# A change to a kernel

A Trainium2 kernel in raw Bass. Each change is traced through the code before it is run; then its result is given, and at the end why.

## The inputs

From the reference program:

~~~python
kernel_name = 'mk_recurrent_d1_jaxref_r8_1856e0'
~~~

The reference program's inputs, by name, type and shape:

~~~text
L0_attn_x: float32 [2, 1024, 512]
L0_attn_w_qkv: float32 [1536, 512]
L0_attn_b_qkv: float32 [1536]
L0_attn_w_out: float32 [512, 512]
L0_attn_b_out: float32 [512]
L0_ffn_w_gate: float32 [8, 170, 64]
L0_ffn_w_up: float32 [8, 170, 64]
L0_ffn_w_down: float32 [8, 64, 170]
~~~

## The kernel

This version passes the check below. Parts that the changes do not touch are left out, as marked.

~~~python
import concourse.bass as bass
from concourse import mybir
from contextlib import ExitStack
B, S, D, H = 2, 1024, 512, 32
HD = D // H
T = B * S
P = 128
KT = D // P
CH = 512
NCH = T // CH
TT = CH // P
OC = 8
HO, DO = 1366 // OC, D // OC
HID = OC * HO
HT = -(-HID // P)
GRP = HO // 2
EPS = 1e-5
TRIPLES = [(1, 2, 3), (1, 4, 5), (1, 7, 6), (2, 4, 6), (2, 5, 7), (3, 4, 7), (3, 6, 5)]
QH = 4
# ... lines 20 to 23 left out
ROWS_MAX = ROWS_QK + 3
ROWS_ALL = ROWS_MAX + 2
HALF = P // 2
# ... lines 27 to 32 left out
W_BOUND = 2.0 ** 15
W_LARGEST = 2.0 ** 14
A_SCALE = 2.0 ** -7
# ... lines 36 to 54 left out
NQK = 2 * KT
TILES = NQK + TT
LN_STEPS = 4 + 4 + 1 + 4 + 4
NSIG = 3
RING = 6
NWT = 4 * KT
# ... lines 61 to 79 left out
ROWS_AT = 5
# ... lines 81 to 89 left out
NST = len(STEPS)
COLS = [sum(w for _, _, w in blocks) for _, blocks in STEPS]
DIAG = [n for n, (c, blocks) in enumerate(STEPS) if blocks[0][0] >= 4 * c]
ENDS = [max(n for n, st in enumerate(STEPS) if st[0] == c) for c in range(S // CH)]
# ... lines 94 to 100 stand in the diff
KT_EARLY = KT - 1
PIECES = 12
PROJ_BANKS = [4, 5, 7] * 2 + [4, 5, 0, 1, 2, 3, 7, 4, 5, 6]
FCH = [2, 3, 0, 1]
# ... lines 105 to 108 left out
def position(u, i):
    if u == 0:
        at = i - (i > ROWS_AT)
        return at, at % MRING
# ... lines 113 to 153 left out
def program(nc, x, w_qkv, b_qkv, w_out, b_out, w_gate, w_up, w_down, alibi, out):
    f32, bf16, f16, i32 = mybir.dt.float32, mybir.dt.bfloat16, mybir.dt.float16, mybir.dt.int32
    ALU, ACT, AX = mybir.AluOpType, mybir.ActivationFunctionType, mybir.AxisListType
# ... lines 157 to 163 left out
    o_scr = nc.dram_tensor("o_scr", [B, 2, NQ, P, CH], f32, kind="Internal").ap()
    r_scr = nc.dram_tensor("r_scr", [B, 2, NQ, QH, CH], f32, kind="Internal").ap()
# ... lines 166 to 168 left out
    with top:
        def alloc(stack, name, shape, dt):
            return stack.enter_context(nc.sbuf_tensor(name, shape, dt))
        def sem(name):
            return top.enter_context(nc.semaphore(name))
        psum = top.enter_context(nc.psum_tensor("psum", [P, 8, CH], f32))
        banks = [psum[:, i, :] for i in range(8)]
        identf = alloc(top, "identf", [P, P], f32)
# ... lines 177 to 181 left out
        ones = alloc(top, "ones", [P, P], f32)
        primer = alloc(top, "primer", [P, 16], f32)
        wscale = alloc(top, "wscale", [P, 4], f32)
# ... lines 185 to 189 left out
        OW = alloc(top, "OW", [P, 2, KT, D], f16)
# ... lines 191 to 202 left out
        at = [0]
# ... lines 204 to 206 left out
        MG = take(N_MG).bitcast(f16).rearrange("p (t w h) -> p t w h", t=KT, w=2)
        MD = take(N_MD).bitcast(f16).rearrange("p (t d) -> p t d", t=HT)
# ... lines 209 to 213 left out
        NG, ND = 2 * 2 * OC * DO, OC * HO
        GN = shared[0:GRP, 0:NG].rearrange("p (w g j d) -> p w g j d", w=2, g=2, j=OC)
        DN = shared[:, NG:NG + ND].rearrange("p (j d) -> p j d", j=OC)
# ... lines 217 to 219 left out
        one = ExitStack()
# ... lines 221 to 223 left out
        wslot = [(wnat, wroom)[i // 2][:, i % 2 * KT * D:(i % 2 + 1) * KT * D].rearrange("p (t d) -> p t d", t=KT) for i in range(4)]
        NMDN = OC // 2 * ND
        MDn = wnat[:, 0:NMDN // 2].bitcast(bf16).rearrange("p (k i d) -> p k i d", k=OC // 2, i=OC)
        TTs = wnat[:, NMDN // 2:NMDN // 2 + ND].bitcast(bf16).rearrange("p (w j o) -> p w j o", w=2, j=OC)
        dneg = MDn[:, 0]
        gneg = TTs[0:GRP, 1].rearrange("p j o -> p (j o)")[:, 0:NG // 2]
        qk_stage = [alloc(one, f"qk_stage{i}", [P, 2, CH], f16) for i in range(2)]
        rest = [alloc(one, f"rest{i}", [P, CH], f32) for i in range(2)]
        v_stage = [alloc(one, f"v_stage{i}", [P, D], f32) for i in range(2)]
# ... lines 233 to 238 left out
        newton = alloc(one, "newton", [P, 2, TT], f32)
        b_col = alloc(one, "b_col", [P, 3 * KT], f32)
        bs_col = alloc(one, "bs_col", [P, NQK], f32)
        bv_row = alloc(one, "bv_row", [P, D], f32)
# ... lines 243 to 248 stand in the diff
        biased = alloc(one, "biased", [P, 4], f32)
        both = alloc(one, "both", [P, 2], f32)
        inverse = alloc(one, "inverse", [P, 2], f32)
        rounded = alloc(one, "rounded", [P, 2], f32)
# ... lines 253 to 258 left out
        dump = [QKs[i // 2][:, i % 2].rearrange("p h t -> p (h t)").bitcast(bf16) for i in range(4)]
# ... lines 260 to 264 left out
        bo_row = alloc(two, "bo_row", [P, D], f32)
        den = alloc(two, "den", [P, NCH, P], f32)
# ... lines 267 to 288 left out
        x_rows = [probs[j + 1] for j in range(NCH)]
        s_const = sem("s_const")
        x_tile_loaded = [sem(f"x_tile_loaded{i}") for i in range(TT)]
        x_loaded = sem("x_loaded")
        w0_loaded = [sem(f"w0_loaded{i}") for i in range(KT)]
        w_loaded = [sem(f"w_loaded{i}") for i in range(4)]
        ffn_loaded = sem("ffn_loaded")
# ... lines 296 to 300 left out
        xl_done = sem("xl_done")
        x_kept = [sem(f"x_kept{i}") for i in range(2)]
        squared = sem("squared")
        sum_done = sem("sum_done")
# ... lines 305 to 310 stand in the diff
        wl_done = sem("wl_done")
        asum_done = sem("asum_done")
        mean_ready = sem("mean_ready")
# ... lines 314 to 322 left out
        mdt_done = sem("mdt_done")
        md_done = sem("md_done")
        tile_done = sem("tile_done")
        evac_done = sem("evac_done")
# ... lines 327 to 330 left out
        f_filled = sem("f_filled")
# ... lines 332 to 338 left out
        x_rows_loaded = [sem(f"x_rows_loaded{i}") for i in range(NCH)]
# ... lines 340 to 359 left out
        num_loaded = [sem(f"num_loaded{i}") for i in range(NCH)]
        rec_loaded = [sem(f"rec_loaded{i}") for i in range(NCH)]
        num_late = [sem(f"num_late{i}") for i in range(NCH)]
        rec_late = [sem(f"rec_late{i}") for i in range(NCH)]
        tok_loaded = [sem(f"tok_loaded{i}") for i in range(NCH)]
# ... lines 365 to 373 left out
        last_done = sem("last_done")
        fin_stored = sem("fin_stored")
        NTT = 4
# ... lines 377 to 402 stand in the diff
                return og, kt, W16[:, 0, kt, og * D:(og + 1) * D], W16[:, 1, kt, og * D:(og + 1) * D]
            return og, kt, OW[:, 0, kt, :], OW[:, 1, kt, :]
        def stack_uses(t):
            return (t // SLOTS + 1) * NLOAD * 16
# ... lines 407 to 418 stand in the diff
            def next_x(c):
                sp.wait_ge(xt_done, c * KT)
                sp.dma_start(xin[:], xf[c * CH:(c + 1) * CH, :].rearrange("(t p) d -> p t d", p=P)).then_inc(x_loaded, 16)
# ... lines 422 to 448 left out
            def store_gated(j, t):
                n = j * TT + t
                sp.wait_ge(f_evac, j * FTILES + 2 * HT + t + 1)
                rows = slice(FCH[j] * CH + t * P, FCH[j] * CH + (t + 1) * P)
                sp.dma_start(g_scr[rows, :], g_stage[n % 2]).then_inc(g_stored[n % 2], 16)
                sp.wait_ge(y_done, n + 1)
                sp.dma_start(y_scr[rows, :], y_stage[n % 2]).then_inc(y_stored[n % 2], 16)
            def x_again(j):
                c = FCH[j]
                sp.wait_ge(f_filled, (j - 2) * FTILES + 2 * HT)
                sp.wait_ge(x_kept[c], 16)
# ... lines 460 to 477 stand in the diff
                if c < 2:
                    sp.wait_ge(xl_done, c * KT + KT)
                    sp.dma_start(x_scr[c], X16[c][:].rearrange("p a k t -> p (a k t)")).then_inc(x_kept[c], 16)
                store_qkv(c)
                if c + 2 < NCH:
                    next_x(c + 2)
            sp.wait_ge(c_stored, 16)
            for i in range(2):
                sp.wait_ge(qk_stored[i], 16 + NCH * KT * 16)
                sp.wait_ge(v_stored[i], 16 + NCH * TT // 2 * 16)
# ... lines 488 to 492 left out
            sp.wait_ge(mg_done, OC)
# ... lines 494 to 497 left out
            def denominators(c, k0, k1):
                src = o_scr[c // 2, c % 2].rearrange("q (h x d) t -> x d (q h) t", x=2, d=HD)[1, 0]
                sp.dma_start(den[32 * k0:32 * k1, c, :], src[8 * k0:8 * k1].rearrange("n (a t) -> n a t", t=P)).then_inc(den_loaded, 16)
# ... lines 501 to 503 left out
            def reciprocals(c, k0, k1, signal):
                for kt in range(k0, k1):
                    src = r_scr[c // 2, c % 2, 2 * kt:2 * kt + 2].rearrange("u h t -> (u h) t").unsqueeze(1)
                    sp.dma_start(rec_of[c][kt], src.to_broadcast([2 * QH, HD, CH])).then_inc(signal, 16)
            def sums(c, k0, k1, signal):
                for kt in range(k0, k1):
                    src = o_scr[c // 2, c % 2, 2 * kt:2 * kt + 2].rearrange("u (h x d) t -> x (u h) d t", x=2, d=HD)
# ... lines 511 to 595 left out
        def _(pool):
# ... lines 597 to 612 left out
            for u in range(2):
                rows = slice(u * HALF, (u + 1) * HALF)
# ... lines 615 to 639 left out
            for c in range(2):
                pool.wait_ge(num_loaded[c], KT * 16)
                pool.wait_ge(rec_loaded[c], KT * 16)
                for kt in range(KT):
                    nc.gpsimd.tensor_tensor(num[c][:, kt, :], num[c][:, kt, :], rec_of[c][kt], ALU.mult).then_inc(att_done, 1)
# ... lines 645 to 651 left out
        def _(act):
# ... lines 653 to 655 left out
            def split_x(c, kt):
                if c >= 2 and kt == 0:
                    act.wait_ge(x_kept[c % 2], 16)
                act.wait_ge(xt_done, c * KT + kt + 1)
                nc.scalar.activation(X16[c % 2][:, 0, kt, :], banks[(SIDE_X[c] + kt) % 2], ACT.Identity, scale=X_SCALE).then_inc(xh_done, 1)
            def high_weight(n):
                og, kt, hi, _ = weight(n)
                act.wait_ge(scale_ready, og + 1)
                act.wait_ge(wt_done, n + 1)
                src = wt_bank(n) if n < 2 * KT else banks[SIDE_W[n] % 2]
# ... lines 666 to 672 stand in the diff
                src = banks[(SIDE_TERN + n) % 2].bitcast(bf16)[:, 0:OC * (GRP + 1)].rearrange("p (j g o) -> p j g o", g=2, o=GRP + 1)
                nc.scalar.activation(TTs[:, w, jq * (OC // 2):(jq + 1) * (OC // 2), :].rearrange("p j (g o) -> p j g o", g=2),
                                     src[:, :, :, 0:GRP], ACT.Identity).then_inc(tt_copied, 1)
            def place_down(i):
                for k in range(OC):
                    j, sign = OCT[k][i]
                    rows = slice(DO * (k % 2), DO * (k % 2 + 1))
                    nc.scalar.mul(MDn[rows, k // 2, i, :], dtern[rows, j, :], sign).then_inc(mdn_act, 1)
            def copy_down(m):
                rows = hidden_rows(m)
                act.wait_ge(mdt_done, m + 1)
                nc.scalar.activation(MD[0:rows, m, :], banks[(SIDE_DOWN + m) % 2][0:rows].bitcast(bf16)[:, 0:D], ACT.Identity).then_inc(md_done, 1)
            def sizes():
                act.wait_ge(ffn_loaded, 6 * 16)
                act.wait_ge(asum_done, 1)
                for w in range(2):
                    nc.scalar.activation(gtern[:, w].rearrange("p g j d -> p (g j d)"), GN[:, w].rearrange("p g j d -> p (g j d)"), ACT.Abs,
                                         accum_out=asum[0:GRP, w:w + 1]).then_inc(asum_done, 1)
                nc.scalar.activation(dtern[0:DO].rearrange("p j d -> p (j d)"), DN[0:DO].rearrange("p j d -> p (j d)"), ACT.Abs,
                                     accum_out=asum[0:DO, 2:3]).then_inc(asum_done, 1)
            def evacuate(c, m):
                act.wait_ge(tile_done, c * TILES + m + 1)
                act.wait_ge(q3_done, c * NQK + m + 1)
                nc.scalar.activation(rest[m % 2][:], ring_bank(c * TILES + m), ACT.Identity, bias=bs_col[:, m:m + 1], scale=QK_SCALE).then_inc(q1_done, 1)
# ... lines 697 to 718 stand in the diff
                    if c < 2 and 2 - c <= m < 2 - c + KT:
                        high_weight((2 + c) * KT + m - 2 + c)
                    if c == 2 and 1 <= m <= NTT:
                        copy_ternary(m - 1)
                    if c == 2 and m == NTT + 1:
                        act.wait_ge(tern_dn, 1)
                    if c == 2 and m > NTT:
# ... lines 726 to 744 stand in the diff
                act.wait_ge(pv_done, t * NST + n + 1)
                if t == 0 and pair == 0 and 1 <= n <= NCH:
                    act.wait_ge(y_done, n * TT)
                nc.scalar.activation(probs[n % PSLOTS][:, 2 * pair:2 * pair + 2, 0:COLS[n]], s_bank[pair][:, :, 0:COLS[n]],
# ... lines 749 to 753 left out
            def tangent(j, p):
# ... lines 755 to 762 left out
                if j * FSIG + t >= NSIG:
                    if t < NSIG:
                        act.wait_ge(f_evac, j * FTILES - NSIG + t + 1)
                    elif t < HT + NSIG:
# ... lines 767 to 769 left out
                nc.scalar.activation(hid[t % NSIG][0:n], f_bank(tile)[0:n], ACT.Tanh, scale=scale[0:n, 0:1]).then_inc(f_sig, 1)
            def high(j, t):
                n = hidden_rows(t)
# ... lines 773 to 778 stand in the diff
                    exponential(t, n, pair)
                    if pair == 1 and n == LAG - 2 and t > 0:
                        copy_out(t - 1, 1, ENDS[1])
# ... lines 782 to 793 left out
        def _(dve):
            scaled = [0]
            meant = [0]
            def link(ins, signal, count):
                count[0] += 1
                ins.then_inc(signal, 1)
                dve.wait_ge(signal, count[0])
            def normalise_x(c, stage):
                base = c * LN_STEPS
                if stage == 0:
                    if c:
                        dve.wait_ge(x_loaded, c * 16)
                    for t in range(TT):
                        if c == 0:
                            dve.wait_ge(x_tile_loaded[t], 16)
                        nc.vector.bn_stats(stats[:, t, :], xin[:, t, :]).then_inc(ln_step, 1)
                if stage == 1:
                    dve.wait_ge(ln_step, base + 4)
                    for t in range(TT):
                        nc.vector.bn_aggr(moments[:, t, :], stats[:, t, :]).then_inc(ln_step, 1)
                if stage == 2:
                    dve.wait_ge(ln_step, base + 8)
                    nc.vector.tensor_scalar(var_eps[:], moments[:, :, 1], EPS, None, ALU.add).then_inc(ln_step, 1)
                if stage == 3:
                    dve.wait_ge(std_done, c + 1)
                    nc.vector.reciprocal(rstd0[:], std[:]).then_inc(ln_step, 1)
                    dve.wait_ge(ln_step, base + 10)
                    nc.vector.tensor_tensor(newton[:, 0], var_eps[:], rstd0[:], ALU.mult).then_inc(ln_step, 1)
                    dve.wait_ge(ln_step, base + 11)
                    nc.vector.scalar_tensor_tensor(out=newton[:, 1], in0=newton[:, 0], scalar=-0.5, in1=rstd0[:],
                                                   op0=ALU.mult, op1=ALU.mult).then_inc(ln_step, 1)
                    dve.wait_ge(ln_step, base + 12)
                    nc.vector.scalar_tensor_tensor(out=rstd[:], in0=newton[:, 1], scalar=1.5, in1=rstd0[:],
                                                   op0=ALU.add, op1=ALU.mult).then_inc(ln_step, 1)
                if stage == 4:
                    dve.wait_ge(ln_step, base + 13)
                    for t in range(TT):
                        nc.vector.tensor_scalar(xin[:, t, :], xin[:, t, :], moments[:, t, 0:1], rstd[:, t:t + 1],
                                                ALU.subtract, ALU.mult).then_inc(ln_step, 1)
            def split_x(c, kt):
                dve.wait_ge(xh_done, c * KT + kt + 1)
                nc.vector.scalar_tensor_tensor(out=X16[c % 2][:, 1, kt, :], in0=banks[(SIDE_X[c] + kt) % 2], scalar=X_SCALE, in1=X16[c % 2][:, 0, kt, :],
                                               op0=ALU.mult, op1=ALU.subtract).then_inc(xl_done, 1)
            def low_weight(n):
                og, kt, hi, lo = weight(n)
                dve.wait_ge(wh_done, n + 1)
                src = wt_bank(n) if n < 2 * KT else banks[SIDE_W[n] % 2]
# ... lines 841 to 849 stand in the diff
                nc.vector.tensor_scalar(wscale[:, one].bitcast(i32), biased[:, one].bitcast(i32), EXPONENT, None, ALU.bitwise_and).then_inc(scale_ready, 1)
            def inverse_of(n, factor, out, signal):
                one = slice(n, n + 1)
# ... lines 853 to 865 stand in the diff
                inverse_of(0, 1.0 / INV_SCALE, exp_scale, (c_ready, 1))
            def value_scales():
                scale_of(2)
                dve.wait_ge(scale_ready, 3)
                link(nc.vector.tensor_scalar(bvs_row[:], bv_row[:], wscale[:, 2:3], X_SCALE, ALU.mult, ALU.mult), scale_step, scaled)
            def out_scales():
                scale_of(3)
                dve.wait_ge(scale_ready, 4)
                link(nc.vector.tensor_scalar(rounded[:, 1:2], wscale[:, 2:3], A_SCALE, None, ALU.mult), scale_step, scaled)
                link(nc.vector.tensor_tensor(both[:, 1:2], rounded[:, 1:2], wscale[:, 3:4], ALU.mult), scale_step, scaled)
                inverse_of(1, 1.0, out_scale, (scale_step, 1))
                scaled[0] += 1
            def ffn_scales():
                dve.wait_ge(mean_ready, 1)
                nc.vector.tensor_scalar(mean[:], banks[SIDE_MEAN % 2][:, 0:3], 1.0 / (OC * HO * DO), None, ALU.mult).then_inc(mean_read, 1)
                dve.wait_ge(mean_read, 1)
                nc.vector.tensor_scalar(half[:], mean[:], 0.5, None, ALU.mult)
                nc.vector.tensor_scalar(gate_half[:], mean[:, 0:1], 0.5 / X_SCALE, None, ALU.mult)
                link(nc.vector.tensor_tensor(gu_scale[:], mean[:, 0:1], mean[:, 1:2], ALU.mult), mean_step, meant)
                nc.vector.tensor_scalar(down_half[:], gu_scale[:], mean[:, 2:3], 0.5 / (X_SCALE * X_SCALE * H_SCALE), ALU.mult, ALU.mult).then_inc(mean_read, 1)
                link(nc.vector.tensor_scalar(nhalf[:], mean[:], -0.5, None, ALU.mult), mean_step, meant)
                dve.wait_ge(mean_read, 2)
                dve.wait_ge(scale_step, scaled[0])
                nc.vector.tensor_tensor(fin_scale[:], out_scale[:], down_half[:], ALU.mult).then_inc(fin_ready, 1)
# ... lines 890 to 901 left out
            def place_gate_up(k):
                for i in range(OC):
                    j, sign = OCT[k][i]
                    rows = slice(DO * (i % 2), DO * (i % 2 + 1))
                    last = nc.vector.tensor_scalar(MG[rows, i // 2, :, k * HO:(k + 1) * HO], TTs[rows, :, j, :], sign, None, ALU.mult)
                last.then_inc(mg_done, 1)
            def place_down(i):
                for k in range(OC):
                    j, sign = OCT[k][i]
                    rows = slice(DO * (k % 2), DO * (k % 2 + 1))
                    nc.vector.tensor_scalar(MDn[rows, k // 2, i, :], dtern[rows, j, :], sign, None, ALU.mult).then_inc(mdn_dve, 1)
            def third(c, m):
                dve.wait_ge(q1_done, c * NQK + m + 1)
                dve.wait_ge(qk_stored[m % 2], c * (KT * 16) + m // 2 * 16 + 16)
                nc.vector.tensor_copy(qk_stage[m % 2][:, 0, :], rest[m % 2][:]).then_inc(evac_done, 1)
            def values(c, t):
                dve.wait_ge(tile_done, c * TILES + NQK + t + 1)
                dve.wait_ge(v_stored[t % 2], c * (TT // 2 * 16) + t // 2 * 16 + 16)
                nc.vector.tensor_tensor(v_stage[t % 2][:].rearrange("p (q d h) -> p q h d", q=NQ, h=QH),
                                        ring_bank(c * TILES + NQK + t).rearrange("p (q h d) -> p q h d", q=NQ, h=QH),
                                        bvs_row[:].rearrange("p (q h d) -> p q h d", q=NQ, h=QH), ALU.add).then_inc(evac_done, 1)
# ... lines 923 to 942 stand in the diff
                    if c < 2 and 2 - c <= m < 2 - c + KT:
                        low_weight((2 + c) * KT + m - 2 + c)
                    if c == 1 and m == 6:
# ... lines 946 to 965 stand in the diff
                at, bank = position(t, i)
                s = t % 2
                dve.wait_ge(max_filled, at + 1)
                if i == ROWS_AT:
                    dve.wait_ge(m_stacked, t * 32)
                    nc.vector.tensor_copy(mrows[:], m_bank[bank][0:2 * QH * KB, 0:P // 2].bitcast(f16)).then_inc(max_read, 1)
# ... lines 972 to 974 left out
                if masked_tile(qb, k0, keys):
                    dve.wait_ge(s_const, CONSTS)
                    dve.wait_ge(max_read, at - 1 + MRING)
                    for hh in range(n):
                        cols = slice(hh * keys, (hh + 1) * keys)
                        last = nc.vector.tensor_tensor_reduce(out=mshown[at % 2][:, cols], in0=m_bank[bank][:, cols], in1=ahead[:, CH - keys:], scale=1.0,
                                                              scalar=LOWEST, op0=ALU.add, op1=ALU.max, accum_out=dst[:, hh, :])
                    last.then_inc(max_read, 1)
# ... lines 983 to 985 left out
            def parts(t):
# ... lines 987 to 993 left out
                nc.vector.tensor_scalar(high, found, -1.0 / M_SCALE, None, ALU.mult).then_inc(max_step, 1)
# ... lines 995 to 1026 left out
            def invert(c, k0, k1, loads):
                dve.wait_ge(den_loaded, loads * 16)
                rows = den[32 * k0:32 * k1, c, :]
# ... lines 1030 to 1085 left out
            for n in range(11, NCH * TT):
                finish(n)
        @block.tensor
        def _(pe):
            def side(k):
                if k >= 2:
                    pe.wait_ge(*SIDES[k - 2])
                return banks[k % 2]
            def transpose_x(c, kt):
                if kt == 0:
                    pe.wait_ge(ln_step, (c + 1) * LN_STEPS)
                bank = side(SIDE_X[c] + kt)
# ... lines 1098 to 1108 stand in the diff
                else:
                    bank = wt_bank(n)
                    if n > KT:
                        pe.wait_ge(wl_done, n - KT)
                for t in range(TT):
                    last = nc.tensor.transpose(bank[:, t * P:(t + 1) * P], wslot[og][:, t, kt * P:(kt + 1) * P], identf[:])
# ... lines 1115 to 1143 stand in the diff
                last.then_inc(tile_done, 1)
            def value(c, t):
                tok, cols = slice(t * P, (t + 1) * P), slice(2 * D, 3 * D)
                bank = ring_bank(c * TILES + NQK + t)
                if c == 0 and t == 0:
                    pe.wait_ge(wl_done, 3 * KT)
                free(c * TILES + NQK + t)
                for kt in range(KT):
                    nc.tensor.matmul(bank, X16[c % 2][:, 0, kt, tok], W16[:, 0, kt, cols], start=(kt == 0), stop=False)
                    nc.tensor.matmul(bank, X16[c % 2][:, 0, kt, tok], W16[:, 1, kt, cols], start=False, stop=False)
                    last = nc.tensor.matmul(bank, X16[c % 2][:, 1, kt, tok], W16[:, 0, kt, cols], start=False, stop=(kt == KT - 1))
                last.then_inc(tile_done, 1)
            def transpose_ternary(n):
                if n == 0:
                    pe.wait_ge(tern_gu, 2)
                w, jq = divmod(n, 2)
                dst = side(SIDE_TERN + n).bitcast(bf16)
                for jj in range(OC // 2):
                    for g in range(2):
                        at = (jj * 2 + g) * (GRP + 1)
                        for r in range(2):
                            last = nc.tensor.transpose(dst[DO * r:DO * (r + 1), at:at + GRP],
                                                       gtern[:, w, g, jq * (OC // 2) + jj, :], identb[0:GRP, 0:GRP])
                last.then_inc(tt_done, 1)
            mdn = MDn.rearrange("p k i d -> p k (i d)")
            def transpose_down(m):
                if m == 0:
                    pe.wait_ge(mdn_act, ACT_DOWN * OC)
                    pe.wait_ge(mdn_dve, (OC - ACT_DOWN) * OC)
                dst = side(SIDE_DOWN + m).bitcast(bf16)
                for k in range(OC // 2):
# ... lines 1175 to 1193 stand in the diff
                        transpose_weight((2 + c) * KT + m - 2 + c)
                    if c == 1 and m == 6:
                        pe.wait_ge(asum_done, 4)
                        nc.tensor.matmul(side(SIDE_MEAN)[:, 0:3], ones[:], asum[:], start=True, stop=True).then_inc(mean_ready, 1)
                    if c == 2 and 1 <= m <= NTT:
# ... lines 1199 to 1201 left out
                for t in range(TT):
                    value(c, t)
                    if c + 1 == NCH:
                        transpose_down(NQK - 1 + t)
                    elif t == 0:
                        transpose_x(c + 1, 0)
                        transpose_x(c + 1, 1)
                    elif t < TT - 1:
                        transpose_x(c + 1, t + 1)
            def fill_max(t, i):
                at, bank = position(t, i)
                s = t % SLOTS
                if i == 0:
                    if t == 0:
                        pe.wait_ge(q_ones, SLOTS * 2 * 16)
                        pe.wait_ge(evac_done, NCH * TILES)
                    pe.wait_ge(stacked[s], stack_uses(t))
                pe.wait_ge(max_read, at + 1)
# ... lines 1220 to 1227 left out
                rows = slice(u * HALF, u * HALF + ROWS_MAX)
                tile = m_bank[bank][:, 0:n * keys].rearrange("p (n k) -> p n k", n=n)
                for hh in range(n):
                    last = nc.tensor.matmul(tile[:, hh, :], Qs[s][rows, pair + hh, qb * P:(qb + 1) * P], Ks[s][rows, pair + hh, k0:k0 + keys],
                                            start=(hh == 0), stop=(hh == n - 1))
                last.then_inc(max_filled, 1)
            def scores(t, n, pair):
# ... lines 1235 to 1241 left out
                for kb, at, cols in blocks:
                    for u in range(2):
                        rows = slice(u * HALF, u * HALF + ROWS_ALL)
                        last = nc.tensor.matmul(s_bank[pair][:, u, at:at + cols], Ks[s][rows, pair, kb * P:(kb + 1) * P],
                                                Qs[s][rows, pair, (c + 1) * CH - cols:(c + 1) * CH], start=(at == 0), stop=n not in DIAG)
                if n in DIAG:
                    apart = max(blocks[-1][1] // P, 1)
                    for r in range(2):
                        for u in range(2):
                            half = slice(u * HALF, (u + 1) * HALF)
                            squares = s_bank[pair][:, u, :].rearrange("p (a q) -> p a q", q=P)[:, 0:(len(blocks) - 1) * apart + 1:apart, r * HALF:(r + 1) * HALF]
                            last = nc.tensor.matmul(squares, causal[half, r], unit[half, 0, 0:HALF].unsqueeze(1).to_broadcast([HALF, len(blocks), HALF]),
                                                    start=False, stop=(r == 1))
                last.then_inc(s_filled, 1)
            def products(t, n):
# ... lines 1257 to 1263 left out
                for kb, at, cols in blocks:
                    for h in range(QH):
                        last = nc.tensor.matmul(pv_bank[32 * h:32 * h + 32, CH - cols:CH], Vs[s][:, kb, h::QH],
                                                probs[n % PSLOTS][:, h, at:at + cols], start=(kb == 0), stop=(kb == 4 * c + 3))
                last.then_inc(pv_done, 1)
            def ffn(j, p):
                tile = j * FTILES + p
                bank = f_bank(tile)
# ... lines 1272 to 1278 stand in the diff
                    t, w = divmod(p, 2)
                    n = hidden_rows(t)
                    if p == 0 and j >= 2:
                        pe.wait_ge(x_back[j % 2], 16)
                    if j == 0:
                        pe.wait_ge(mg_done, (t * P + n - 1) // HO + 1)
                    for kt in range(KT):
                        wt = MG[:, kt, w, t * P:t * P + n]
                        nc.tensor.matmul(bank[0:n], wt, X16[j % 2][:, 0, kt, :], start=(kt == 0), stop=False)
                        last = nc.tensor.matmul(bank[0:n], wt, X16[j % 2][:, 1, kt, :], start=False, stop=(kt == KT - 1))
                else:
                    t = p - 2 * HT
                    tok = slice(t * P, (t + 1) * P)
                    if j == 0 and t == 0:
                        pe.wait_ge(md_done, HT)
                    for k in range(HT):
# ... lines 1295 to 1298 left out
                        last = nc.tensor.matmul(bank, HLs[0:n, k, tok], MD[0:n, k, :], start=False, stop=(k == HT - 1))
                last.then_inc(f_filled, 1)
            def project(n, k0, k1):
                c, t = divmod(n, TT)
                tok, bank = slice(t * P, (t + 1) * P), banks[PROJ_BANKS[n]]
# ... lines 1304 to 1316 left out
                for kt in range(k0, k1):
# ... lines 1318 to 1321 left out
                    last = nc.tensor.matmul(bank, low[:, kt, tok], OW[:, 0, kt, :], start=False, stop=(kt == KT - 1))
# ... lines 1323 to 1360 left out
~~~

## The check

Each version is built for the chip and then run in the instruction-level simulator with its race detector on. The run must end, and the outputs must be finite and agree with the reference within bounds. A version can fail by a data race, a semaphore race, a deadlock, NaN or inf, wrong values, a read of memory that it has not written, or a refusal by the build. The simulator fills memory that was never written with NaN and refuses most reads of bytes that still belong to an earlier tile. The race detector takes semaphore waits and drains, with what follows from them, as order. Queue order serves between TensorE's matmuls and transposes, except in the row-tile case below; on another engine it does not order a compute instruction's write after an earlier compute instruction's read, whatever the distance. It also counts as data races, when nothing orders them, two engines on one PSUM bank and 32-partition quadrant, reads included; two matmuls from different row tiles of one tiling mode into one bank and quadrant; and two Pool instructions in which different Q7 cores both read or both write the same 16 partitions, the cores being counted from each operand's start partition. A wait on an engine's compute instruction covers its earlier compute instructions. Most reads of SBUF or PSUM bytes last written under another tensor's name are refused, padding included.

## Change 1, to the kernel above

~~~diff
--- before.py
+++ after.py
@@ -94,7 +94,7 @@
 LEAD = 11
 LAG = 3
 PSLOTS = 5
-CONSTS = 15
+IDENTITY, CONSTS = 8, 15
 SUMS_AT, INVERT_AT = NQ + 1, NQ + 2
 RECIPROCALS_AT = [NQ + 3, NQ + 4]
 TOKENS_AT = [NQ + 4, NQ + 5]
@@ -243,6 +243,7 @@
         bvs_row = alloc(one, "bvs_row", [P, D], f32)
         wsum = alloc(one, "wsum", [P, 10], f32)
         bsquares = alloc(one, "bsquares", [P, 3 * KT], f32)
+        total = alloc(one, "total", [P, 4], f32)
         bound = alloc(one, "bound", [P, 4], f32)
         root = alloc(one, "root", [P, 4], f32)
         halved = alloc(one, "halved", [P, 4], f32)
@@ -305,6 +306,7 @@
         scale_step = sem("scale_step")
         scale_ready = sem("scale_ready")
         c_ready = sem("c_ready")
+        bias_ready = sem("bias_ready")
         c_stored = sem("c_stored")
         wt_done = sem("wt_done")
         wh_done = sem("wh_done")
@@ -377,26 +379,27 @@
         ACT_DOWN = 6
         NLOAD = 2 * (2 * 3 + 1) + 1
         MSTEP = 3
-        LN_AT = [2, 3, 4, 5, 6]
-        ROOT_AT = 4
+        LN_AT = [[2, 3, 4, 5, 6], [2, 3, 4, 5, 6], [1, 2, 2, 3, 4]]
+        ROOT_AT = [4, 4, 2]
         s_bank = [psum[:, 0:2, :], psum[:, 2:4, :]]
         m_bank = [banks[4], banks[5], banks[7]]
         pv_bank = banks[6]
-        f_banks = [banks[i] for i in (6, 0, 2, 1, 3)]
+        f_banks = [banks[i] for i in (6, 1, 2, 0, 3)]
         def f_bank(tile):
             return f_banks[tile % FRING]
         def ring_bank(g):
-            return banks[2 + (g + 3) % RING]
+            return banks[(7, 5, 6, 2, 3, 4)[g % RING]]
         def wt_bank(n):
             return banks[(2, 3, 4, 5, 6, 2, 3, 4)[n]]
-        SIDES = [(xl_done, kt + 1) for kt in range(KT)] + [(scale_ready, 3)] + [(wl_done, n + 1) for n in range(2 * KT, 3 * KT)]
+        SIDES = [(xl_done, kt + 1) for kt in range(KT)] + [(scale_ready, 2), (scale_ready, 3)] + [(wl_done, n + 1) for n in range(2 * KT, 3 * KT)]
         SIDES += [(xl_done, KT + kt + 1) for kt in range(KT)] + [(scale_ready, 4)] + [(wl_done, n + 1) for n in range(3 * KT, NWT)]
         SIDES += [(mean_read, 1)] + [(xl_done, 2 * KT + kt + 1) for kt in range(KT)] + [(tt_copied, n + 1) for n in range(NTT)]
         SIDES += [(xl_done, 3 * KT + kt + 1) for kt in range(KT)] + [(md_done, m + 1) for m in range(HT)]
-        SIDE_X = [0, 9, 19, 27]
-        SIDE_SUM = {2: 4, 3: 13}
-        SIDE_W = {n: (5 if n < 3 * KT else 14 - KT) + n - 2 * KT for n in range(2 * KT, NWT)}
-        SIDE_MEAN, SIDE_TERN, SIDE_DOWN = 18, 23, 31
+        SIDE_X = [0, 10, 20, 28]
+        SIDE_SUM = {1: 4, 2: 5, 3: 14}
+        SIDE_W = {n: (6 if n < 3 * KT else 15 - KT) + n - 2 * KT for n in range(2 * KT, NWT)}
+        SIDE_MEAN, SIDE_TERN, SIDE_DOWN = 19, 24, 32
+        SQUARES = [(0, KT + 1), (KT + 1, KT + 3), (KT + 3, KT + 5), (KT + 5, KT + 6)]
         def weight(n):
             og, kt = divmod(n, KT)
             if og < 3:
@@ -407,12 +410,24 @@
         block = top.enter_context(nc.Block())
         @block.sync
         def _(sp):
+            def load_gated(m):
+                if m < 4:
+                    w, g = divmod(m, 2)
+                    src = (w_gate, w_up)[w][:, g * GRP:(g + 1) * GRP, :].rearrange("j p d -> p j d")
+                    sp.dma_start(GN[:, w, g], src).then_inc(ffn_loaded, 16)
+                elif m < 6:
+                    rows = slice(DO * (m - 4), DO * (m - 3))
+                    sp.dma_start(DN[rows], w_down.rearrange("j o d -> o j d")).then_inc(ffn_loaded, 16)
+                elif m == 6:
+                    sp.dma_start(wslot[3], w_out.rearrange("(t p) d -> p t d", p=P)).then_inc(w_loaded[3], 16)
             def store_qkv(c):
                 for m in range(NQK):
                     scr = q_scr if m < KT else k_scr
                     sp.wait_ge(q3_done, c * NQK + m + 1 + 2)
                     sp.dma_start(scr[c // 2, :, (m % KT) * P:(m % KT + 1) * P, c % 2 * CH:(c % 2 + 1) * CH].rearrange("r p t -> p r t"),
                                  qk_stage[m % 2][:]).then_inc(qk_stored[m % 2], 16)
+                    if c == 0:
+                        load_gated(m)
                 for t in range(TT):
                     sp.wait_ge(evac_done, c * TILES + NQK + t + 1)
                     sp.dma_start(v_scr[c * CH + t * P:c * CH + (t + 1) * P, :], v_stage[t % 2][:]).then_inc(v_stored[t % 2], 16)
@@ -460,18 +475,11 @@
                 sp.dma_start(X16[c][:].rearrange("p a k t -> p (a k t)"), x_scr[c]).then_inc(x_back[c], 16)
             for t in range(TT):
                 sp.dma_start(xin[:, t, :], xf[t * P:(t + 1) * P, :]).then_inc(x_tile_loaded[t], 16)
-            for kt in range(KT):
-                sp.dma_start(wslot[0][:, :, kt * P:(kt + 1) * P], w_qkv[0:D, kt * P:(kt + 1) * P].rearrange("(t p) d -> p t d", p=P)
-                             ).then_inc(w0_loaded[kt], 16)
+            for t in range(TT):
+                sp.dma_start(wslot[0][:, t, :], w_qkv[t * P:(t + 1) * P, :]).then_inc(w0_loaded[t], 16)
             for og in range(1, 3):
                 sp.dma_start(wslot[og], w_qkv[og * D:(og + 1) * D, :].rearrange("(t p) d -> p t d", p=P)).then_inc(w_loaded[og], 16)
             next_x(1)
-            for w, src in enumerate((w_gate, w_up)):
-                for g in range(2):
-                    sp.dma_start(GN[:, w, g], src[:, g * GRP:(g + 1) * GRP, :].rearrange("j p d -> p j d")).then_inc(ffn_loaded, 16)
-            for r in range(2):
-                sp.dma_start(DN[DO * r:DO * (r + 1)], w_down.rearrange("j o d -> o j d")).then_inc(ffn_loaded, 16)
-            sp.dma_start(wslot[3], w_out.rearrange("(t p) d -> p t d", p=P)).then_inc(w_loaded[3], 16)
             sp.wait_ge(c_ready, 1)
             sp.dma_start(c_scr.rearrange("r p t -> (r p t)").rearrange("(a t) -> a t", a=P), c_rows[:]).then_inc(c_stored, 16)
             for c in range(NCH):
@@ -666,7 +674,7 @@
                 nc.scalar.activation(hi, src, ACT.Identity, scale=wscale[:, og:og + 1]).then_inc(wh_done, 1)
             def squares(og):
                 act.wait_ge(w_loaded[og], 16)
-                nc.scalar.activation(dump[og], wslot[og].rearrange("p t d -> p (t d)"), ACT.Square, accum_out=wsum[:, 3 + og:4 + og]).then_inc(squared, 1)
+                nc.scalar.activation(dump[og], wslot[og].rearrange("p t d -> p (t d)"), ACT.Square, accum_out=wsum[:, SQUARES[og][0]:SQUARES[og][0] + 1]).then_inc(squared, 1)
             def copy_ternary(n):
                 w, jq = divmod(n, 2)
                 act.wait_ge(tt_done, n + 1)
@@ -697,22 +705,19 @@
             root_of(0)
             for kt in range(KT):
                 act.wait_ge(w0_loaded[kt], 16)
-                nc.scalar.activation(dump[0][:, kt * D:(kt + 1) * D].rearrange("p (t d) -> p t d", t=KT), wslot[0][:, :, kt * P:(kt + 1) * P], ACT.Square,
-                                     accum_out=wsum[:, kt:kt + 1]).then_inc(squared, 1)
+                nc.scalar.activation(dump[0][:, kt * D:(kt + 1) * D], wslot[0][:, kt, :], ACT.Square, accum_out=wsum[:, kt:kt + 1]).then_inc(squared, 1)
             act.wait_ge(bias_loaded, 32)
             for i in range(3):
-                nc.scalar.activation(bsquares[:, i * KT:(i + 1) * KT], b_col[:, i * KT:(i + 1) * KT], ACT.Square, accum_out=wsum[:, 7 + i:8 + i]).then_inc(squared, 1)
-            split_x(0, 0)
-            split_x(0, 1)
+                at = SQUARES[i][1] - 1
+                nc.scalar.activation(bsquares[:, i * KT:(i + 1) * KT], b_col[:, i * KT:(i + 1) * KT], ACT.Square, accum_out=wsum[:, at:at + 1]).then_inc(squared, 1)
             for kt in range(KT):
                 high_weight(kt)
-                if kt < 2:
-                    split_x(0, 2 + kt)
+                split_x(0, kt)
             squares(1)
             for kt in range(KT):
                 high_weight(KT + kt)
             squares(2)
-            act.wait_ge(c_ready, 2)
+            act.wait_ge(bias_ready, 2)
             for c in range(NCH):
                 for m in range(NQK):
                     evacuate(c, m)
@@ -726,19 +731,19 @@
                         place_down(m - NTT - 1)
                     if c == 3 and m >= 2:
                         copy_down(m - 2)
-                    if m == ROOT_AT and c + 1 < NCH:
+                    if c + 1 < NCH and m == ROOT_AT[c]:
                         root_of(c + 1)
                 if c == 0:
                     squares(3)
                 for t in range(TT):
                     if c + 1 < NCH:
                         split_x(c + 1, t)
-                    if c == 2 and t < ACT_DOWN - 3:
-                        place_down(3 + t)
                     if c == 3:
                         copy_down(6 + t)
                 if c == 0:
                     sizes()
+                for i in range(3, ACT_DOWN if c == 2 else 3):
+                    place_down(i)
             copy_down(HT - 1)
             def exponential(t, n, pair):
                 act.wait_ge(s_filled, t * (2 * NST) + 2 * n + pair + 1)
@@ -773,6 +778,7 @@
                 act.wait_ge(f_evac, j * FTILES + 2 * t + 2)
                 nc.scalar.activation(HHs[0:n, t, :], hid[t % NSIG][0:n], ACT.Identity).then_inc(hh_done, 1)
             act.wait_ge(mean_read, 2)
+            act.wait_ge(c_ready, 2)
             for w in ORDER:
                 if w[0] == "scores":
                     t, n, pair = w[1:]
@@ -841,9 +847,10 @@
                 nc.vector.scalar_tensor_tensor(out=lo, in0=src, scalar=wscale[:, og:og + 1], in1=hi, op0=ALU.mult, op1=ALU.subtract).then_inc(wl_done, 1)
             def scale_of(og):
                 dve.wait_ge(sum_done, og + 1)
-                src = banks[7] if og < 2 else banks[SIDE_SUM[og] % 2]
+                src = banks[SIDE_SUM[og] % 2] if og else banks[7]
                 one = slice(og, og + 1)
-                link(nc.vector.tensor_scalar(bound[:, one], src[:, one], W_BOUND ** -2, W_LARGEST ** -2, ALU.mult, ALU.max), scale_step, scaled)
+                link(nc.vector.tensor_reduce(total[:, one], src[:, 0:SQUARES[og][1] - SQUARES[og][0]], AX.X, ALU.add), scale_step, scaled)
+                link(nc.vector.tensor_scalar(bound[:, one], total[:, one], W_BOUND ** -2, W_LARGEST ** -2, ALU.mult, ALU.max), scale_step, scaled)
                 link(nc.vector.reciprocal(root[:, one], bound[:, one]), scale_step, scaled)
                 link(nc.vector.tensor_scalar(halved[:, one].bitcast(i32), root[:, one].bitcast(i32), 1, None, ALU.logical_shift_right), scale_step, scaled)
                 link(nc.vector.tensor_scalar(biased[:, one].bitcast(i32), halved[:, one].bitcast(i32), HALF_BIAS, None, ALU.add), scale_step, scaled)
@@ -853,13 +860,12 @@
                 link(nc.vector.reciprocal(inverse[:, one], both[:, one]), scale_step, scaled)
                 link(nc.vector.tensor_scalar(rounded[:, one], inverse[:, one], ROUND_UP * factor, None, ALU.mult), scale_step, scaled)
                 nc.vector.tensor_scalar(out[:].bitcast(i32), rounded[:, one].bitcast(i32), EXPONENT, None, ALU.bitwise_and).then_inc(*signal)
-            def query_key_scales():
-                for i in range(2):
-                    if i:
-                        scale_of(1)
-                    dve.wait_ge(scale_ready, i + 1)
-                    link(nc.vector.tensor_scalar(bs_col[:, KT * i:KT * (i + 1)], b_col[:, KT * i:KT * (i + 1)], wscale[:, i:i + 1], A_SCALE,
-                                                 ALU.mult, ALU.mult), scale_step, scaled)
+            def bias_scales(i):
+                scale_of(i)
+                dve.wait_ge(scale_ready, i + 1)
+                nc.vector.tensor_scalar(bs_col[:, KT * i:KT * (i + 1)], b_col[:, KT * i:KT * (i + 1)], wscale[:, i:i + 1], A_SCALE,
+                                        ALU.mult, ALU.mult).then_inc(bias_ready, 1)
+            def score_scales():
                 link(nc.vector.tensor_scalar(rounded[:, 1:2], wscale[:, 0:1], A_SCALE * A_SCALE, None, ALU.mult), scale_step, scaled)
                 link(nc.vector.tensor_tensor(both[:, 0:1], rounded[:, 1:2], wscale[:, 1:2], ALU.mult), scale_step, scaled)
                 nc.vector.tensor_scalar(c_rows[:], ones[:, 0:c_rows.shape[-1]], both[:, 0:1], None, ALU.mult).then_inc(c_ready, 1)
@@ -923,20 +929,18 @@
             nc.vector.memset(asum[:], 0.0).then_inc(asum_done, 1)
             for stage in range(5):
                 normalise_x(0, stage)
-            scale_of(0)
-            split_x(0, 0)
-            split_x(0, 1)
+            bias_scales(0)
             for kt in range(KT):
                 low_weight(kt)
-                if kt < 2:
-                    split_x(0, 2 + kt)
-            query_key_scales()
+                split_x(0, kt)
+            bias_scales(1)
             for kt in range(KT):
                 low_weight(KT + kt)
+            score_scales()
             for c in range(NCH):
                 for m in range(NQK):
                     third(c, m)
-                    if c == 0 and m == 1:
+                    if c == 0 and m == 2:
                         value_scales()
                     if c == 1 and m == 0:
                         out_scales()
@@ -946,20 +950,24 @@
                         ffn_scales()
                     if c == 2 and m == 0:
                         ternary_down()
-                    if c == 2 and m in (1, 2):
-                        place_down(OC - 3 + m)
-                    if c == 2 and m == NTT + 1:
+                    if c == 2 and m in (3, 5):
+                        place_down(OC - 2 + m // 5)
+                    if c == 2 and m == 6:
                         dve.wait_ge(tt_copied, NTT)
-                    if c == 2 and m > NTT:
-                        place_gate_up(m - NTT - 1)
-                    if c == 3 and m < OC - 3:
-                        place_gate_up(3 + m)
-                    if c + 1 < NCH and m in LN_AT:
-                        normalise_x(c + 1, LN_AT.index(m))
+                    if c == 2 and m >= 6:
+                        place_gate_up(m - 6)
+                    if c == 3 and m < OC - 2:
+                        place_gate_up(2 + m)
+                    if c + 1 < NCH:
+                        for stage in range(5):
+                            if LN_AT[c][stage] == m:
+                                normalise_x(c + 1, stage)
                 for t in range(TT):
                     values(c, t)
-                    if c + 1 < NCH:
-                        split_x(c + 1, t)
+                    if c + 1 < NCH and t == 0:
+                        split_x(c + 1, 0)
+                    if c + 1 < NCH and t < TT - 1:
+                        split_x(c + 1, t + 1)
                     if c == 1 and t < 2:
                         ternary_gate_up(t)
             def read_max(t, i):
@@ -1098,11 +1106,16 @@
                 for t in range(TT):
                     last = nc.tensor.transpose(bank[:, t * P:(t + 1) * P], xin[:, t, kt * P:(kt + 1) * P], identf[:])
                 last.then_inc(xt_done, 1)
+            def first_weights():
+                for t in range(TT):
+                    pe.wait_ge(w0_loaded[t], 16)
+                    for kt in range(KT):
+                        last = nc.tensor.transpose(wt_bank(kt)[:, t * P:(t + 1) * P], wslot[0][:, t, kt * P:(kt + 1) * P], identf[:])
+                        if t == TT - 1:
+                            last.then_inc(wt_done, 1)
             def transpose_weight(n):
                 og, kt, _, _ = weight(n)
-                if og == 0:
-                    pe.wait_ge(w0_loaded[kt], 16)
-                elif kt == 0:
+                if kt == 0:
                     pe.wait_ge(w_loaded[og], 16)
                 if n >= 2 * KT:
                     bank = side(SIDE_W[n])
@@ -1115,29 +1128,28 @@
                 last.then_inc(wt_done, 1)
             def sum_squares(og):
                 pe.wait_ge(squared, 7 + og)
-                if og == 1:
-                    pe.wait_ge(scale_ready, 1)
-                bank = banks[7] if og < 2 else side(SIDE_SUM[og])
-                columns = [(0, 1, 2, 3, 7), (4, 8), (5, 9), (6,)][og]
-                for i in columns:
-                    last = nc.tensor.matmul(bank[:, og:og + 1], ones[:], wsum[:, i:i + 1], start=(i == columns[0]), stop=(i == columns[-1]))
-                last.then_inc(sum_done, 1)
+                bank = side(SIDE_SUM[og]) if og else banks[7]
+                c0, c1 = SQUARES[og]
+                nc.tensor.matmul(bank[:, 0:c1 - c0], ones[:], wsum[:, c0:c1], start=True, stop=True).then_inc(sum_done, 1)
             def free(g):
                 if g >= RING:
                     pe.wait_ge(evac_done, g - RING + 1)
-                elif g == 2:
-                    pe.wait_ge(scale_ready, 2)
+                elif g == 0:
+                    pe.wait_ge(scale_ready, 1)
                 else:
-                    pe.wait_ge(wl_done, (4, 5, 0, 6, 7, 8)[g])
+                    pe.wait_ge(wl_done, KT - 1 + g)
             def query_key(c, m):
                 cols = slice(m * P, (m + 1) * P)
                 bank = ring_bank(c * TILES + m)
-                if m == 0:
+                if m == 0 and c:
                     pe.wait_ge(xl_done, (c + 1) * KT)
                 if c == 0 and m == KT:
                     pe.wait_ge(wl_done, 2 * KT)
                 free(c * TILES + m)
                 for kt in range(KT):
+                    if c == 0 and m == 0:
+                        pe.wait_ge(wl_done, kt + 1)
+                        pe.wait_ge(xl_done, kt + 1)
                     nc.tensor.matmul(bank, W16[:, 0, kt, cols], X16[c % 2][:, 0, kt, :], start=(kt == 0), stop=False)
                     nc.tensor.matmul(bank, W16[:, 0, kt, cols], X16[c % 2][:, 1, kt, :], start=False, stop=False)
                     last = nc.tensor.matmul(bank, W16[:, 1, kt, cols], X16[c % 2][:, 0, kt, :], start=False, stop=(kt == KT - 1))
@@ -1175,19 +1187,22 @@
                     last = nc.tensor.transpose(dst[0:hidden_rows(m), k * P:(k + 1) * P],
                                                mdn[:, k, m * P:m * P + hidden_rows(m)], identb[:])
                 last.then_inc(mdt_done, 1)
-            pe.wait_ge(s_const, CONSTS)
-            for kt in range(KT):
-                transpose_weight(kt)
+            pe.wait_ge(s_const, IDENTITY)
+            first_weights()
             sum_squares(0)
             for kt in range(KT):
                 transpose_x(0, kt)
-            for kt in range(KT):
-                transpose_weight(KT + kt)
             for c in range(NCH):
                 for m in range(NQK):
                     query_key(c, m)
+                    if c == 0 and m == 0:
+                        pe.wait_ge(s_const, CONSTS)
+                        sum_squares(1)
                     if c == 0 and m < 2:
-                        sum_squares(1 + m)
+                        transpose_weight(KT + 2 * m)
+                        transpose_weight(KT + 2 * m + 1)
+                    if c == 0 and m == 2:
+                        sum_squares(2)
                     if c == 1 and m == 0:
                         sum_squares(3)
                     if c < 2 and 2 - c <= m < 2 - c + KT:
@@ -1272,7 +1287,7 @@
                 if tile >= FRING:
                     pe.wait_ge(f_evac, tile - FRING + 1)
                 elif tile in (0, 2, 4):
-                    pe.wait_ge(evac_done, NCH * TILES - (4, 0, 2, 0, 1)[tile])
+                    pe.wait_ge(evac_done, NCH * TILES - (3, 0, 2, 0, 1)[tile])
                 else:
                     pe.wait_ge(md_done, HT - 1 + (tile == 3))
                 if p < 2 * HT:
~~~

### Trace

1. The diff, in order.
- Adds `IDENTITY = 8` (`s_const`), buffer `total` and semaphore `bias_ready`.
- `LN_AT` and `ROOT_AT` become per chunk.
- `f_banks` swaps banks 0 and 1; `ring_bank` is renumbered; `SIDES` gains an entry, and the `SIDE_*` indices shift.
- `SQUARES` relays out `wsum`.
- SP: gate, up, down and out loads move into `store_qkv(0)`; `w0_loaded` goes by row tile.
- ACT: square columns, `split_x` order, the wait on `bias_ready`, `c_ready` later, `place_down(3..5)` later.
- DVE: `total` reduction, `bias_scales`/`score_scales`, new loop placements.
- PE: `first_weights`, one-matmul sums, `free`, interleaved transposes, FFN threshold.

2. `wsum` columns. SQUARES is (0,5), (5,7), (7,9), (9,10). ACT writes 0..3 and bias columns 4, 6, 8 (`SQUARES[i][1] - 1`), which makes `squared` 7. `squares(1)`, `(2)`, `(3)` write 5, 7, 9 at counts 8, 9, 10. `pe.wait_ge(squared, 7 + og)` therefore covers each range, and all ten columns have a writer.

3. The sum lands in 5, 2, 2 or 1 PSUM columns. `tensor_reduce` reads exactly `src[:, 0:n]` in fp32 into `total[:, one]`, and `link` waits before `bound` reads it. VectorE may read PSUM and reduce along the free axis. Each group is one matmul with start and stop, so no written-bits carry over. The earlier code added the same columns by accumulation, so the value agrees up to rounding.

4. Side slots: 0-3 x0, 4 sum1, 5 sum2, 6-9 weights 8..11, 10-13 x1, 14 sum3, 15-18 weights 12..15, 19 mean, 20-23 x2, 24-27 ternary, 28-31 x3, 32-42 down. `SIDE_W[8]` = 6, `SIDE_W[11]` = 9, `SIDE_W[12]` = 15-4+4 = 15. Slot 4 waits `xl_done` 3, slot 5 `xl_done` 4, slot 6 `scale_ready` 2, slot 7 `scale_ready` 3. Slot 14 waits SIDES[12] = `xl_done` 7, slot 19 `wl_done` 15, slot 32 `xl_done` 15. Each wait names the last reader of that bank, and PE uses the slots in order. `scale_of(1)`, `(2)`, `(3)` read banks 0, 1, 0, which match.

5. Do ring banks collide with startup tenants? Tiles 0..5 use 7, 5, 6, 2, 3, 4. Bank 7 held sum 0: `scale_ready` 1. Banks 5, 6, 2, 3, 4 held weights 3..7: `wl_done` 4, 5, 6, 7, 8, which is `KT - 1 + g`. `low_weight` follows `wh_done`, so ACT's read is covered too. Weights 5, 6, 7 reuse banks 2, 3, 4 after `wl_done` 1, 2, 3; weight 4 takes fresh bank 6. Every startup reuse is ordered.

6. `first_weights`. Trip t=0 waits `w0_loaded[0]` and writes columns 0..127 of banks 2..5; t=3 finishes banks 2..5 with `wt_done` 1..4. The Trainium skill's TensorE page says MATMULs complete in program order, so count 1 means bank 2 is complete. ACT then reads bank 2. The square reads `wslot[0][:, kt, :]` under `w0_loaded[kt]`, the same row tile the DMA wrote.

7. Startup cycle? PE: weights 0-3, sum 0, `transpose_x(0, 0..1)`, then side 2 needs `xl_done` 1. ACT does `high_weight(0)`, `split_x(0,0)`; DVE does `bias_scales(0)` from sum 0, `low_weight(0)`, `split_x(0,0)`. This moves. `query_key(0,0)` waits, per kt, for `wl_done` and `xl_done` kt+1, both made before DVE asks for sum 1. `sum_squares(1)` follows, with `squared` 8 available from ACT. Weights 4,5 come next, then tile 1 (needs `wl_done` 4), then weights 6,7. Tile 2 needs `wl_done` 5, within reach. SP's `c_ready` 1 comes after `low_weight(7)`, which needs no evacuation. No cycle.

8. m=2 of chunk 0: ACT `evacuate(0,2)`, then `high_weight(8)` needs `scale_ready` 3. DVE runs `third(0,2)`, then `value_scales()`, before `low_weight(8)`; sum 2 is issued after tile 2 and before weight 8. That closes.

9. Biases: `bias_scales` reads `b_col` after `sum_done`, which follows ACT's `bias_loaded` wait. ACT evacuates after `bias_ready` 2, covering all eight columns. `exp_scale` is read only after the moved `c_ready` 2 wait in the printed code. `score_scales` links `rounded` and `both` before reading each.

10. `s_const` 8: `first_weights` reads `identf`, and sum 0 reads `ones`, before the 15 count. The instructions that increment `s_const`, and their order, are left out, so the printed lines cannot settle whether count 8 covers both. DVE's `ones` read for `c_rows` follows sum 1, which is after the 15 wait.

11. Moved loads: m=0..3 gate/up with (w,g) = (0,0), (0,1), (1,0), (1,1); m=4,5 down at rows 0:64 and 64:128; m=6 out. That is six `ffn_loaded` increments, and the 96 wait is in `sizes()` after chunk 0. `squares(3)` needs the m=6 load, whose store waits `q3_done` 9; ACT has evacuated m=7 by then. No wait turns back.

12. Layer norm: for c=2 DVE runs stage 0 at m=1, stages 1 and 2 at m=2, stage 3 at m=3, stage 4 at m=4. ACT's root at m=2 needs stage 2, which needs only `third(2,2)` from ACT, already fed. `x_loaded` 48 comes from `next_x(3)`, issued after chunk 1's stores. Stage waits on `ln_step` and the reload of `xin` order the reused statistics.

13. Chunk turn: PE issues x transposes 0,1 after value 0, 2 after value 1, 3 after value 2. DVE splits 0,1 after value 0, then 2, 3. Transpose 1 of chunk 1 waits side 9's `wl_done` 12; for chunk 2 `mean_read` 1; for chunk 3 `tt_copied` 4. All are earlier work, so split 1 before `values(c,1)` does not block.

14. Placements: DVE `place_down` m=3 gives 8-2+0 = 6, m=5 gives 7; ACT does 0..2 and 3..5. PE wants 48 and 16, which match. `place_gate_up` gives 0,1 at m=6,7, then 2..7: eight, after `tt_copied` 4 at m=6.

15. FFN start: last ring tiles 44..47 sit in banks 6, 2, 3, 4. FFN tiles 0, 2, 4 in banks 6, 2, 3 wait `evac_done` 45, 46, 47. Down copies 9 and 10 are slots 41 and 42, banks 1 and 0; FFN tiles 1 and 3 in banks 1 and 0 wait `md_done` 10 and 11. The bank swap matches the shifted parity.

16. `total` adds 16 bytes per partition, small growth. Weighing: no printed line yields a race, cycle or wrong value. The riskiest new access is sum 0's read of `ones` with `identf` under `pe.wait_ge(s_const, IDENTITY)`, whose increments are left out; among the visible accesses, ring reuse is closed by `pe.wait_ge(wl_done, KT - 1 + g)`. The forecast is a pass.

Verdict before the run: it passes the check (chance of passing: 77 in 100).

### Result

The version passed the check. It also gave the right result on a Trainium2 chip.

## Why change 1 passed

A near version failed with a data race:

~~~text
PsumBankConflict: PSUM bank conflict (core 0): Activation READ(psum) and the earlier PE WRITE(psum) both use PSUM bank 0, partitions 0-31, and nothing orders them: the earlier instruction is PE instruction #833 and engine Activation is only synchronized with PE instructions through #817.
Prior Instruction I-6916 :  PE Matmult out=[dt.float32@psum_set:[[4096, 128], [1, 512]]] in=[dt.float16@X160_set+3584:[[4096, 128], [1, 512]], dt.float16@room_set+9520:[[32896, 128], [1, 128]]] start_tensor_calc=False stop_tensor_calc=True tile_size=(128, 128) tile_position=(0, 0)  update:S[f_filled]++1
[cut]
~~~

From that version to this one:

~~~diff
--- before.py
+++ after.py
@@ -385,5 +385,5 @@
         m_bank = [banks[4], banks[5], banks[7]]
         pv_bank = banks[6]
-        f_banks = [banks[i] for i in (6, 0, 2, 1, 3)]
+        f_banks = [banks[i] for i in (6, 1, 2, 0, 3)]
         def f_bank(tile):
             return f_banks[tile % FRING]
~~~

The easiest place to break is the handover from the last down-projection copies to the first FFN tiles. With `SIDE_DOWN` at 32 and HT = 11, `transpose_down(9)` uses slot 41, bank 1, and `transpose_down(10)` uses slot 42, bank 0. ACT reads those banks in `copy_down` and then raises `md_done` to 10 and 11.

FFN tile 1 waits `md_done` 10 and tile 3 waits 11, from `pe.wait_ge(md_done, HT - 1 + (tile == 3))`. So tile 1 must take bank 1 and tile 3 bank 0, which `(6, 1, 2, 0, 3)` gives.

The near version kept `(6, 0, 2, 1, 3)`. There tile 1 writes bank 0 after count 10, while `copy_down(10)` may still read it. The message shows an ACT read against a PE write in bank 0 that updates `f_filled`. Those are likely `copy_down(10)` and tile 1; the message does not name the read.

In the kernel before this change the same tuple was safe because `SIDE_DOWN` was 31: copy 9 used bank 0 and copy 10 bank 1.

The rule is the checker's: two engines on one bank and quadrant need an order. The Trainium skill's PSUM page gives the same hazard as a chip error. Tiles 0, 2 and 4 wait `evac_done` 45, 46 and 47 for ring tiles 44, 45 and 46 in banks 6, 2 and 3.

The trace in hindsight. The forecast was right. Step 15 decides it: it places down copies 9 and 10 in banks 1 and 0 and pairs them with FFN tiles 1 and 3, the exact lines the near version got wrong. Steps 4 and 5 recount correctly for the side slots and ring banks. Step 16 ranked the constants wait as riskier than this handover, though step 15 had closed it. Step 10 rested on left-out lines; the clean simulator run settles, for the simulator, that `s_const` 8 covers `identf` and `ones`. The correct chip result adds evidence for that one run.

To carry over. When an entry is inserted into an alternating PSUM bank sequence, every later slot changes parity, so recompute which bank each final reader holds and match it to the count the next user of that bank waits for.
